# A change to a kernel

A Trainium2 kernel in raw Bass. Each change is traced through the code before it is run; then its result is given, and at the end why.

## The inputs

From the reference program:

~~~python
kernel_name = 'mk_flamingo_gated_d2_seqx_r8_19c38b'
~~~

The reference program's inputs, by name, type and shape:

~~~text
x: float32 [8, 128, 512]
ctx_4096: float32 [8, 128, 512]
mask_1x1xSxS2_ff0: float32 [1, 1, 128, 128]
g_xattn: float32 [2]
g_ffn: float32 [2]
L0_xattn_q_proj_w: float32 [4096, 512]
L0_xattn_k_proj_w: float32 [1024, 512]
L0_xattn_v_proj_w: float32 [1024, 512]
L0_xattn_o_proj_w: float32 [512, 4096]
L0_xattn_q_norm_w: float32 [128]
L0_xattn_k_norm_w: float32 [128]
L0_ffn_up: float32 [16, 32, 128]
L0_ffn_down: float32 [16, 128, 32]
L0_ffn_perm: int32 [512]
L1_xattn_Wt: float32 [128, 128]
L1_xattn_Wp: float32 [128, 128]
L1_xattn_Wg: float32 [128, 128]
L1_xattn_Wz: float32 [128, 16]
L1_xattn_gn_w: float32 [128]
L1_xattn_gn_b: float32 [128]
L1_ffn_gate_w: float32 [8, 512]
L1_ffn_gate_b: float32 [8]
L1_ffn_expert_w: float32 [8, 512, 512]
L1_ffn_expert_b: float32 [8, 512]
~~~

## The kernel

This version passes the check below. Parts that the changes do not touch are left out, as marked.

~~~python
from contextlib import ExitStack
import concourse.bass as bass
from concourse.bass import IndirectOffsetOnAxis
from concourse import mybir
F32 = mybir.dt.float32
F32R = mybir.dt.float32r
I32 = mybir.dt.int32
ALU = mybir.AluOpType
ACT = mybir.ActivationFunctionType
LN_EXP_SET = "natural_log_exp_and_others"
AX_X = mybir.AxisListType.X
P = 128
B = 8
# ... lines 14 to 17 left out
HG = 4
# ... lines 19 to 39 left out
def reached(eng, sem, value):
    if not (isinstance(value, int) and value <= 0):
        eng.wait_ge(sem, value)
# ... lines 43 to 46 left out
def newton_rsqrt(eng, sem, count, half, seed, tmp, out, three_halves):
    eng.tensor_tensor(tmp, seed, seed, ALU.mult).then_inc(sem, 1)
    eng.wait_ge(sem, count + 1)
    eng.tensor_tensor(tmp, tmp, half, ALU.mult).then_inc(sem, 1)
    eng.wait_ge(sem, count + 2)
    eng.tensor_tensor(tmp, three_halves[:, 0:tmp.shape[1]], tmp, ALU.subtract).then_inc(sem, 1)
    eng.wait_ge(sem, count + 3)
    return eng.tensor_tensor(out, seed, tmp, ALU.mult)
# ... lines 55 to 87 left out
def project_kv(nc, d, s, block):
    with ExitStack() as ctx:
# ... lines 90 to 125 left out
        v_copied = m.sem("v_copied")
# ... lines 127 to 142 left out
        def _(sp):
# ... lines 144 to 156 left out
            for i in range(NU):
# ... lines 158 to 167 left out
                else:
                    sp.wait_ge(v_copied, i - NK + 1)
# ... lines 170 to 182 left out
        def _(act):
# ... lines 184 to 192 left out
            for i in range(NU):
# ... lines 194 to 208 left out
                else:
# ... lines 210 to 213 left out
                    act.activation(v_st[:, i % 2, :], kv_ps[i % 3][:, :], ACT.Copy).then_inc(v_copied, 1)
# ... lines 215 to 308 left out
        def _(pe):
            for i in range(NU):
                w, b = divmod(i, B)
                if i >= 3:
                    if i - 3 < NK:
                        pe.wait_ge(k_scaled, i - 2)
                    else:
                        pe.wait_ge(v_copied, i - 2 - NK)
# ... lines 317 to 325 left out
                    last = pe.matmul(kv_ps[i % 3][:, :], ctx_hi[:, kt, tok], lo, start=False, stop=(kt == KT - 1))
                last.then_inc(kv_done, 1)
                if 2 <= i < NK + 2:
                    n = i - 2
                    if n == 0:
                        pe.wait_ge(small_ld, 16 * 5)
                    pe.wait_ge(k_scaled, n + 1)
                    reached(pe, kT_copied, n - 1)
                    for h in range(HG):
                        last = pe.transpose(kT_ps[n % 2][:, h * P:(h + 1) * P], k_sb[:, n % 2, h * P:(h + 1) * P],
                                            s.ident[:, :])
                    last.then_inc(kT_done, 1)
                if XT0 <= i < XT0 + B:
                    n = i - XT0
                    pe.wait_ge(xln_done, n + 1)
                    reached(pe, xT_lo_done, n - 1)
                    for kt in range(KT):
                        last = pe.transpose(xT_ps[n % 2][:, kt * P:(kt + 1) * P], xln[:, n % 2, kt * P:(kt + 1) * P],
                                            s.ident[:, :])
                    last.then_inc(xT_done, 1)
        s.kv_sems = m.sems
        s.first_ld, s.wo0_ld, s.kT_stored, s.gates_ready = first_ld, wo_ld, kT_stored, gates_ready
        s.kv_w_lo_done, s.kv_xT_lo_done, s.kT_copied, s.v_copied = w_lo_done, xT_lo_done, kT_copied, v_copied
def attention(nc, d, s, block):
    with ExitStack() as ctx:
        m = Mem(nc, ctx)
        wq_raw, wo_raw = s.w_raw[:, 0, :, :], s.w_raw[:, 1, :, :]
        odd_hi, odd_lo = s.at("odd_hi", [P, 2, KT, D], 80, F32R), s.at("odd_lo", [P, 2, KT, D], 96, F32R)
        mv, xln2 = s.mv, s.hid
        wq_hi, wo_hi = [[w[:, i, :, :] for w in (s.w_hi, odd_hi)] for i in range(2)]
        wq_lo, wo_lo = [[w[:, i, :, :] for w in (s.w_lo, odd_lo)] for i in range(2)]
        kT, v_raw, mask = s.kT, s.v_raw, s.mask
        v_hi = m.sb("v_hi", [P, 4, P], F32R)
        v_lo = m.sb("v_lo", [P, 4, P], F32R)
        sq = s.at("q_sq", [P, HG, HALF], 118)
        qT_sb = m.sb("qT_sb", [P, 2, HG, HALF])
        same = m.sb("same_row", [P, ROWS])
        picked = m.sb("picked", [P, HG * HB, ROWS])
        p_sb = m.sb("p_sb", [P, 2, D])
        pT_hi = m.sb("pT_hi", [P, D], F32R)
        pT_lo = m.sb("pT_lo", [P, D], F32R)
        oT_hi = m.sb("oT_hi", [P, D], F32R)
        oT_lo = m.sb("oT_lo", [P, D], F32R)
        ss = m.sb("q_ss", [P, 2, HG * HB])
        lnss = m.sb("q_lnss", [P, 2, HG * HB])
        seed = m.sb("q_seed", [P, 2, HG * HB])
        val = m.sb("q_val", [P, 2, HG * HB])
        tmp = m.sb("q_tmp", [P, 2, HG * HB])
        rstd = m.sb("q_rstd", [P, 2, HG * HB])
        nmax = m.sb("nmax", [P, 2, HG])
        psum_ = m.sb("prob_sum", [P, 2, HG])
        rsum = m.sb("rsum", [P, 2, HG])
        qeps = m.sb("qeps", [P, 1])
        three_halves = m.sb("three_halves_q", [P, HG * HB])
        qeps_set, three_halves_set = m.sem("qeps_set"), m.sem("three_halves_q_set")
        mT_done, mT_copied = m.sem("mT_done"), s.mT_copied
        wq_ld, wo_ld = m.sem("wq_ld"), m.sem("wo_ld")
        kT_ld = [m.sem(f"kT_ld{i}") for i in range(2)]
        v_ld = [m.sem(f"v_ld{i}") for i in range(2)]
        wq_hi_done, wo_hi_done = m.sem("wq_hi_done"), m.sem("wo_hi_done")
        wq_lo_done, wo_lo_done = m.sem("wq_lo_done"), m.sem("wo_lo_done")
        x_step, xval_done = m.sem("x1_step"), s.xval2_done
        xln_ln, xseed_done, xnewton, xrstd_done = s.xln2_ln, s.xseed2_done, s.xnewton2, s.xrstd2_done
        xln_done, xT_done, xT_copied = s.xln2_done, s.xT2_done, s.xT2_copied
        v_hi_done, v_lo_done = m.sem("v_hi_done"), m.sem("v_lo_done")
        q_done, squared = m.sem("q_done"), m.sem("q_squared")
        ss_done, same_done, picked_done = m.sem("ss_done"), m.sem("same_row_done"), m.sem("ss_picked")
        sumsq_done, ln_done, seed_done = m.sem("q_sumsq"), m.sem("q_ln"), m.sem("q_seeded")
        newton, rstd_done = m.sem("q_newton"), m.sem("q_rstd_done")
        half_done = m.sem("q_half_done")
        qT_copied = m.sem("qT_copied")
        s_done, masked, max_done = m.sem("s_done"), m.sem("masked"), m.sem("max_done")
        exp_done, rsum_done, p_done = m.sem("exp_done"), m.sem("rsum_done"), m.sem("p_done")
        pT_done, pT_hi_done, pT_lo_done = m.sem("pT_done"), m.sem("pT_hi_done"), m.sem("pT_lo_done")
        pv_done, oT_hi_done, oT_lo_done = m.sem("pv_done"), m.sem("oT_hi_done"), m.sem("oT_lo_done")
        o_done, acc_done = m.sem("o_done"), m.sem("acc_done")
        s.stage_sems = m.sems
        s.q_done, s.o_done, s.acc_done, s.pT_lo_done, s.oT_lo_done = q_done, o_done, acc_done, pT_lo_done, oT_lo_done
        xT_ps, z_ps = [s.ps[i] for i in (0, 1, 4, 5)], [s.ps[i] for i in (0, 3, 0, 1)]
        def after(u, b, g, last):
# ... lines 406 to 415 stand in the diff
            for b in range(2, B):
                step(-1, 1, b)
            for b in range(B):
                step(0, 0, b)
            with eng.Fori(0, (G - 4) // 2) as r:
                for b in range(B):
                    step(2 * r + 1, 1, b)
                for b in range(B):
                    step(2 * r + 2, 0, b)
            for g in range(G - 3, G):
                for b in range(B):
                    step(g, g % 2, b)
            for b in range(4):
                step(G, 0, b)
        LN2_LAST = {HB - 1: slice(0, HB), HB + 1: slice(HB, HB + 2), B - 1: slice(HB + 2, B)}
        C45 = LN2_LAST[HB + 1]
        def unit_of(b):
            return b // HB, b % HB, slice(b // HB * HALF, (b // HB + 1) * HALF)
        @block.sync
        def _(sp):
            def loads(g):
                def v_half(c):
                    reached(sp, v_hi_done, 8 * g - 4 + 4 * c)
                    reached(sp, v_lo_done, 8 * g - 4 + 4 * c)
                    sp.dma_start(v_raw[:, 4 * c:4 * c + 4, :], d.v_scr[g, :, 4 * c:4 * c + 4, :])\
                        .then_inc(v_ld[c], 16)
                def kT_half(c):
                    reached(sp, s_done, 8 * g - 4 + 4 * c)
                    sp.dma_start(kT[:, c * HALF:(c + 1) * HALF], d.kT_scr[g, :, c * HALF:(c + 1) * HALF])\
                        .then_inc(kT_ld[c], 16)
                reached(sp, wo_lo_done, 4 * g)
                sp.dma_start(wo_raw[:, :, :], d.wo[g, :, :, :]).then_inc(wo_ld, 16)
                if isinstance(g, int) and g == 1:
                    sp.dma_start(s.exp_b[:, :], d.exp_b).then_inc(s.exp_b_ld, 16)
                v_half(0)
                kT_half(0)
                if not (isinstance(g, int) and g == G - 1):
                    load_wq(g + 1)
                fill(g)
                v_half(1)
                kT_half(1)
            def load_wq(g):
                reached(sp, wq_lo_done, 4 * g - 4)
                sp.dma_start(wq_raw[:, :, :], d.wq[g, :, :, :]).then_inc(wq_ld, 16)
            def fill(e):
                sp.dma_start(d.sorted_x[e].rearrange("(p k) n -> p (k n)", p=P), d.empty).then_inc(s.filled, 16)
            sp.wait_ge(s.kv_w_lo_done, 5 * KT)
            load_wq(1)
            for q in range(2):
                sp.wait_ge(s.v_stored[q], 16 * B)
            loads(1)
            with sp.Fori(2, G - 1) as g:
                loads(g)
            loads(G - 1)
            for dst, src in ((s.gate_w[:, :, :], d.gate_w), (s.gate_b[:, :], d.gate_b), (s.eid[:, :], d.eid),
                             (s.rows_before[:, :], d.rows_before), (s.upto[:, :, :], d.upto), (s.base[:, :], d.base),
                             (s.extra_row[:, :], d.extra_row), (s.token[:, :], d.token), (s.fold[:, :], d.fold)):
                sp.dma_start(dst, src).then_inc(s.gate_ld, 16)
            fill(0)
            sp.wait_ge(s.exp_b_split, 2)
            sp.dma_start(d.exp_b2[0], s.exp_b_hi[:, :].bitcast(F32)).then_inc(s.exp_b_stored, 16)
            sp.dma_start(d.exp_b2[1], s.exp_b_lo[:, :].bitcast(F32)).then_inc(s.exp_b_stored, 16)
            sp.wait_ge(q_done, 8 * G - 8)
            sp.wait_ge(o_done, 8 * G - 8)
            sp.dma_start(s.ctx_nat[:, :, :], d.ctx).then_inc(s.ctx_nat_ld, 16)
        @block.scalar
        def _(act):
            act.wait_ge(s.first_ld[0], 48)
            act.wait_ge(s.wo0_ld, 16)
            act.wait_ge(qeps_set, 1)
            def oT_split(u, b, g, odd):
                act.wait_ge(pv_done, u + 1)
                reached(act, o_done, u)
                act.activation(oT_hi[:, :], oT_ps[:, :], ACT.Copy).then_inc(oT_hi_done, 1)
            def exps(u, b, g, odd):
                act.wait_ge(max_done, u + 1)
                for h in range(HG):
                    last = act.activation(p_sb[:, b % 2, h * P:(h + 1) * P], p_sb[:, b % 2, h * P:(h + 1) * P],
                                          ACT.Exp, bias=nmax[:, b % 2, h:h + 1],
                                          accum_out=psum_[:, b % 2, h:h + 1])
                last.then_inc(exp_done, 1)
            def qT_copy(u, b, g, odd):
                c, h, _ = unit_of(b)
                act.wait_ge(q_done, u + 1)
                reached(act, s_done, u - h - 4)
                act.activation(qT_sb[:, c, h, :], q_ps[b % 2][:, :], ACT.Copy).then_inc(qT_copied, 1)
            def square(u, b, g, odd):
                reached(act, ss_done, 2 * g + b // HG)
                act.activation(sq[:, b % HG, :], q_ps[b % 2][:, :], ACT.Square).then_inc(squared, 1)
            def pT_split(u, b, g, odd):
                act.wait_ge(pT_done, u + 1)
                reached(act, pv_done, u)
                act.activation(pT_hi[:, :], pT_ps[:, :], ACT.Copy).then_inc(pT_hi_done, 1)
            def wq_split(kt):
                def stage(u, b, g, odd):
                    if b or (isinstance(g, int) and g == 0):
                        return
                    act.wait_ge(wq_ld, 16 * g)
                    reached(act, q_done, 8 * g - 8)
                    act.activation(wq_hi[odd][:, kt, :], wq_raw[:, kt, :], ACT.Copy).then_inc(wq_hi_done, 1)
                return stage
            def wo_split(h):
                def stage(u, b, g, odd):
                    if b:
                        return
                    reached(act, wo_ld, 16 * g)
                    reached(act, o_done, 8 * g - 8)
                    act.activation(wo_hi[odd][:, h, :], wo_raw[:, h, :], ACT.Copy).then_inc(wo_hi_done, 1)
                return stage
            def v_split(u, b, g, odd):
                reached(act, v_ld[b // 4], 16 * g)
                reached(act, pv_done, u - 3)
                act.activation(v_hi[:, b % 4, :], v_raw[:, b, :], ACT.Copy).then_inc(v_hi_done, 1)
            def q_seed(u, b, g, odd):
                c, h, _ = unit_of(b)
                if h < HG - 1:
                    return
                act.wait_ge(sumsq_done, 2 * g + c + 1)
                reached(act, rstd_done, 2 * g + c - 1)
                act.activation(lnss[:, c, :], ss[:, c, :], ACT.Ln, bias=qeps[:, 0:1]).then_inc(ln_done, 1)
                act.wait_ge(ln_done, 2 * g + c + 1)
                act.activation(seed[:, c, :], lnss[:, c, :], ACT.Exp, scale=-0.5).then_inc(seed_done, 1)
            def split_bias(u, b, g, odd):
                if isinstance(g, int) and g == 0 and b == B - 2:
                    act.wait_ge(s.exp_b_ld, 16)
                    act.activation(s.exp_b_hi[:, :], s.exp_b[:, :], ACT.Copy).then_inc(s.exp_b_split, 1)
            def seed_ln2(u, b, g, odd):
                if after(u, b, g, HB - 1):
                    act.wait_ge(xval_done, 1)
                    act.activation(s.xtmp[:, 0:HB], s.xval[:, 0:HB], ACT.Ln, scale=2.0).then_inc(xln_ln, 1)
                    act.wait_ge(xln_ln, 1)
                    act.activation(s.xseed[:, 0:HB], s.xtmp[:, 0:HB], ACT.Exp, scale=-0.5).then_inc(xseed_done, 1)
            def seed_ln2_45(u, b, g, odd):
                if after(u, b, g, HB + 1):
                    act.wait_ge(xval_done, 2)
                    act.activation(s.xtmp[:, C45], s.xval[:, C45], ACT.Ln, scale=2.0).then_inc(xln_ln, 1)
                    act.wait_ge(xln_ln, 2)
                    act.activation(s.xseed[:, C45], s.xtmp[:, C45], ACT.Exp, scale=-0.5).then_inc(xseed_done, 1)
            def copy_xT4(u, b, g, odd):
                if after(u, b, g, HB + 1):
                    act.wait_ge(xT_done, HB + 1)
                    act.activation(s.xT2[:, :, HB * P:(HB + 1) * P], blocks(xT_ps[2][:, :]), ACT.Copy)\
                        .then_inc(xT_copied[1], 1)
            def copy_xT(u, b, g, odd):
                if after(u, b, g, HB - 1):
                    act.wait_ge(s.exp_b_stored, 32)
                    for n in (0, 1, 2):
                        act.wait_ge(xT_done, n + 1)
                        act.activation(s.xT2[:, :, n * P:(n + 1) * P], blocks(xT_ps[n][:, :]), ACT.Copy)\
                            .then_inc(xT_copied[1], 1)
            def copy_z(*bs):
                for n in bs:
                    act.wait_ge(s.z_done, n + 1)
                    act.activation(s.z[:, n, :], z_ps[n][:, :], ACT.Copy).then_inc(s.z_copied[1], 1)
            def copy_z01(u, b, g, odd):
                if after(u, b, g, B - 2):
                    copy_z(0, 1)
            def copy_z23(u, b, g, odd):
                if after(u, b, g, B - 1):
                    copy_z(2, 3)
            weights = [(wq_split(kt), 10 - kt) for kt in range(KT)] + [(wo_split(h), 4 - h) for h in range(HG)]
# ... lines 577 to 583 stand in the diff
                pool.wait_ge(v_hi_done, u + 1)
                pool.tensor_tensor(v_lo[:, b % 4, :], v_raw[:, b, :], v_hi[:, b % 4, :].bitcast(F32), ALU.subtract)\
                    .then_inc(v_lo_done, 1)
            def normalize(u, b, g, odd):
                pool.wait_ge(rsum_done, u + 1)
                pool.tensor_tensor(blocks(p_sb[:, b % 2, :]), blocks(p_sb[:, b % 2, :]),
                                   per_block(rsum[:, b % 2, :], P), ALU.mult).then_inc(p_done, 1)
            def wq_split(kt):
                def stage(u, b, g, odd):
                    if b or (isinstance(g, int) and g == 0):
                        return
                    pool.wait_ge(wq_hi_done, 4 * g - 3 + kt)
                    pool.tensor_tensor(wq_lo[odd][:, kt, :], wq_raw[:, kt, :], wq_hi[odd][:, kt, :].bitcast(F32),
                                       ALU.subtract).then_inc(wq_lo_done, 1)
                return stage
            def wo_split(h):
                def stage(u, b, g, odd):
                    if b:
                        return
                    pool.wait_ge(wo_hi_done, 4 * g + h + 1)
                    pool.tensor_tensor(wo_lo[odd][:, h, :], wo_raw[:, h, :], wo_hi[odd][:, h, :].bitcast(F32),
                                       ALU.subtract).then_inc(wo_lo_done, 1)
                return stage
            def q_rstd(u, b, g, odd):
                c, h, _ = unit_of(b)
                if h < HG - 1:
                    return
                pool.wait_ge(half_done, 2 * g + c + 1)
                pool.wait_ge(seed_done, 2 * g + c + 1)
                reached(pool, rstd_done, 2 * g + c)
                reached(pool, masked, u - 7)
                newton_rsqrt(pool, newton, 3 * (2 * g + c), val[:, c, :], seed[:, c, :], tmp[:, c, :],
                             rstd[:, c, :], three_halves).then_inc(rstd_done, 1)
            def normalise_x(n):
                pool.tensor_scalar(xln2[:, n, :], s.x[:, n, :], mv[:, n, 0:1], s.xrstd[:, n:n + 1],
                                   ALU.subtract, ALU.mult).then_inc(xln_done[0], 1)
            def rstd_ln2(u, b, g, odd):
                if after(u, b, g, HB - 1):
                    pool.wait_ge(xseed_done, 1)
                    newton_rsqrt(pool, xnewton, 0, s.xval[:, 0:HB], s.xseed[:, 0:HB], s.xtmp[:, 0:HB],
                                 s.xrstd[:, 0:HB], s.c15).then_inc(xrstd_done, 1)
                    pool.wait_ge(xrstd_done, 1)
                    pool.wait_ge(q_done, 8 * G - 8)
                    pool.wait_ge(o_done, 8 * G - 8)
                    for n in (0, 1):
                        normalise_x(n)
            def rstd_ln2_45(u, b, g, odd):
                if after(u, b, g, HB + 1):
                    pool.wait_ge(xseed_done, 2)
                    newton_rsqrt(pool, xnewton, 3, s.xval[:, C45], s.xseed[:, C45], s.xtmp[:, C45], s.xrstd[:, C45],
                                 s.c15).then_inc(xrstd_done, 1)
            pool.wait_ge(wq_ld, 16)
            pool.wait_ge(same_done, 1)
            pool.wait_ge(squared, 1)
            nc.clear_and_free_semaphores(s.kv_sems)
            pool.memset(three_halves[:, :], 1.5).then_inc(three_halves_set, 1)
            pool.wait_ge(three_halves_set, 1)
            weights = [(wq_split(kt), 10 - kt) for kt in range(KT)] + [(wo_split(h), 4 - h) for h in range(HG)]
            run(pool, weights + [(q_rstd, 4), (v_split, 2), (normalize, 0)],
                [(v_split, 2), (normalize, 0), (q_rstd, 4), (rstd_ln2, -3), (rstd_ln2_45, -3)])
        @block.vector
        def _(dve):
            for i in range(2):
                dve.wait_ge(s.kT_stored[i], 16 * B)
            dve.wait_ge(s.first_ld[2], 48)
            dve.wait_ge(s.gates_ready, 1)
            dve.memset(qeps[:, :], P * EPS).then_inc(qeps_set, 1)
            dve.memset(s.ones[:, :], 1.0).then_inc(s.ones_set, 1)
            dve.memset(s.gate_c[:, :, :], 0.0).then_inc(s.ones_set, 1)
            dve.memset(s.zero[:, :], 0.0).then_inc(s.ones_set, 1)
            dve.wait_ge(s.ones_set, 3)
            dve.tensor_copy(s.ones_r[:, :], s.ones[:, :]).then_inc(s.ones_set, 1)
            for k in range(EXTRA):
                dve.memset(s.steps[:, k:k + 1], float(P * (k + 1))).then_inc(s.ones_set, 1)
            dve.tensor_reduce(same[:, :], s.ident[:, :].rearrange("p (q t) -> p t q", t=ROWS), axis=AX_X, op=ALU.add)\
                .then_inc(same_done, 1)
            dve.wait_ge(same_done, 1)
            dve.wait_ge(mT_done, 1)
            dve.tensor_copy(s.mT[:, :], oT_ps[:, 0:P]).then_inc(mT_copied, 1)
            def oT_split(u, b, g, odd):
                dve.wait_ge(oT_hi_done, u + 1)
                dve.tensor_tensor(oT_lo[:, :], oT_ps[:, :], oT_hi[:, :].bitcast(F32), ALU.subtract)\
                    .then_inc(oT_lo_done, 1)
            def mask_max(u, b, g, odd):
                c, bb, _ = unit_of(b)
                dve.wait_ge(s_done, u + 1)
                if bb == 0:
                    dve.wait_ge(rstd_done, 2 * g + c + 1)
                reached(dve, pT_done, u - 1)
                for h in range(HG):
                    cols = slice(h * P, (h + 1) * P)
                    last = dve.scalar_tensor_tensor(out=p_sb[:, b % 2, cols], in0=s_ps[:, cols],
                                                    scalar=rstd[:, c, h * HB + bb:h * HB + bb + 1], in1=mask[:, :],
                                                    op0=ALU.mult, op1=ALU.add)
                last.then_inc(masked, 1)
                dve.wait_ge(masked, u + 1)
                dve.tensor_reduce(nmax[:, b % 2, :], blocks(p_sb[:, b % 2, :]), axis=AX_X, op=ALU.max,
                                  negate=True).then_inc(max_done, 1)
            def pick_sums(u, b, g, odd):
                c, h, _ = unit_of(b)
                if h < HG - 1:
                    return
                half = 2 * g + c
                dve.wait_ge(ss_done, half + 1)
                reached(dve, sumsq_done, half)
                dve.tensor_tensor(picked[:, :, :], blocks(ss_ps[:, :], HG * HB),
                                  same[:, :].unsqueeze(1).to_broadcast([P, HG * HB, ROWS]), ALU.mult).then_inc(picked_done, 1)
                dve.wait_ge(picked_done, half + 1)
                reached(dve, ln_done, half - 1)
                dve.tensor_reduce(ss[:, c, :], picked[:, :, :], axis=AX_X, op=ALU.add).then_inc(sumsq_done, 1)
            def q_half(u, b, g, odd):
                c, h, _ = unit_of(b)
                if h < HG - 1:
                    return
                dve.wait_ge(sumsq_done, 2 * g + c + 1)
                reached(dve, rstd_done, 2 * g + c - 1)
                dve.tensor_scalar(val[:, c, :], ss[:, c, :], 0.5, 0.5 * P * EPS, ALU.mult, ALU.add).then_inc(half_done, 1)
            def p_recip(u, b, g, odd):
                dve.wait_ge(exp_done, u + 1)
                reached(dve, p_done, u - 1)
                dve.reciprocal(rsum[:, b % 2, :], psum_[:, b % 2, :]).then_inc(rsum_done, 1)
            def pT_split(u, b, g, odd):
                dve.wait_ge(pT_hi_done, u + 1)
                dve.tensor_tensor(pT_lo[:, :], pT_ps[:, :], pT_hi[:, :].bitcast(F32), ALU.subtract)\
                    .then_inc(pT_lo_done, 1)
            def accumulate(u, b, g, odd):
                dve.wait_ge(o_done, u + 1)
                reached(dve, acc_done, u)
                dve.scalar_tensor_tensor(out=s.x[:, b, :], in0=o_ps[b % 2][:, :], scalar=s.tgates[:, 0:1],
                                         in1=s.x[:, b, :], op0=ALU.mult, op1=ALU.add).then_inc(acc_done, 1)
            def x_stats(u, b, g, odd):
                if isinstance(g, int) and g == G - 1:
                    dve.wait_ge(acc_done, u + 1)
                    layernorm_stats(dve, s, b, x_step, 2 * b).then_inc(x_step, 1)
                    if b in LN2_LAST:
                        layernorm_var(dve, s, x_step, 2 * (b + 1), LN2_LAST[b]).then_inc(xval_done, 1)
            def split_bias(u, b, g, odd):
                if isinstance(g, int) and g == 0 and b == B - 1:
                    dve.wait_ge(s.exp_b_split, 1)
                    dve.tensor_tensor(s.exp_b_lo[:, :], s.exp_b[:, :], s.exp_b_hi[:, :].bitcast(F32), ALU.subtract)\
                        .then_inc(s.exp_b_split, 1)
            def copy_xT(u, b, g, odd):
                if after(u, b, g, HB - 1):
                    dve.wait_ge(s.exp_b_stored, 32)
                    for n in (3,):
                        dve.wait_ge(xT_done, n + 1)
                        dve.tensor_copy(s.xT2[:, :, n * P:(n + 1) * P], blocks(xT_ps[n][:, :])).then_inc(xT_copied[0], 1)
            def normalise_ln2(u, b, g, odd):
                if after(u, b, g, HB - 1):
                    dve.wait_ge(xrstd_done, 1)
                    dve.wait_ge(q_done, 8 * G - 8)
                    dve.wait_ge(o_done, 8 * G - 8)
                    for n in (2, 3):
                        dve.tensor_scalar(xln2[:, n, :], s.x[:, n, :], mv[:, n, 0:1], s.xrstd[:, n:n + 1],
                                          ALU.subtract, ALU.mult).then_inc(xln_done[1], 1)
            def normalise_ln2_45(u, b, g, odd):
                if after(u, b, g, HB + 1):
                    dve.wait_ge(xrstd_done, 2)
                    for n in (HB, HB + 1):
                        dve.tensor_scalar(xln2[:, n, :], s.x[:, n, :], mv[:, n, 0:1], s.xrstd[:, n:n + 1],
                                          ALU.subtract, ALU.mult).then_inc(xln_done[1], 1)
            def copy_xT5(u, b, g, odd):
                if after(u, b, g, HB + 1):
                    dve.wait_ge(xT_done, HB + 2)
                    dve.tensor_copy(s.xT2[:, :, (HB + 1) * P:(HB + 2) * P], blocks(xT_ps[3][:, :])).then_inc(xT_copied[0], 1)
# ... lines 749 to 755 stand in the diff
                c, bb, _ = unit_of(b)
                pe.wait_ge(qT_copied, u - bb + HG)
                if bb == 0:
                    reached(pe, kT_ld[c], 16 * g)
                reached(pe, masked, u)
                for h in range(HG):
                    last = pe.matmul(s_ps[:, h * P:(h + 1) * P], qT_sb[:, c, h, bb * P:(bb + 1) * P],
                                     kT[:, b * P:(b + 1) * P], start=True, stop=True)
# ... lines 764 to 769 stand in the diff
                for kt in range(KT):
                    if b == 0 and not (isinstance(g, int) and g == 0):
                        pe.wait_ge(wq_lo_done, 4 * g - 3 + kt)
                    hi, lo = wq_hi[odd][:, kt, head], wq_lo[odd][:, kt, head]
                    xh, xl = s.xT_hi[:, kt, toks], s.xT_lo[:, kt, toks]
                    pe.matmul(q_ps[b % 2][:, :], hi, xh, start=(kt == 0), stop=False)
                    pe.matmul(q_ps[b % 2][:, :], hi, xl, start=False, stop=False)
                    last = pe.matmul(q_ps[b % 2][:, :], lo, xh, start=False, stop=(kt == KT - 1))
                last.then_inc(q_done, 1)
            def sum_squares(u, b, g, odd):
                if b % HG < HG - 1:
                    return
                pe.wait_ge(squared, u + 1)
                pe.wait_ge(s.ones_set, 1)
                reached(pe, picked_done, 2 * g + b // HG)
                heads = sq.rearrange("p h (b q t) -> p h b q t", q=P // ROWS, t=ROWS)
                for q in range(P // ROWS):
                    last = pe.matmul(ss_ps[q * ROWS:(q + 1) * ROWS, :], s.ones[:, 0:ROWS], heads[:, :, :, q, :],
                                     start=True, stop=True)
                last.then_inc(ss_done, 1)
            def p_transpose(u, b, g, odd):
                pe.wait_ge(p_done, u + 1)
                reached(pe, pT_lo_done, u)
                for h in range(HG):
                    last = pe.transpose(pT_ps[:, h * P:(h + 1) * P], p_sb[:, b % 2, h * P:(h + 1) * P],
                                        s.ident[:, :])
                last.then_inc(pT_done, 1)
            def o_proj(u, b, g, odd):
                pe.wait_ge(oT_lo_done, u + 1)
                reached(pe, acc_done, u - 1)
                if after(u, b, g, B - 3):
                    pe.wait_ge(s.z_copied[1], 2)
                for h in range(HG):
                    if b == 0:
                        pe.wait_ge(wo_lo_done, 4 * g + h + 1)
                    oh, ol = oT_hi[:, h * P:(h + 1) * P], oT_lo[:, h * P:(h + 1) * P]
                    pe.matmul(o_ps[b % 2][:, :], oh, wo_hi[odd][:, h, :], start=(h == 0), stop=False)
                    pe.matmul(o_ps[b % 2][:, :], ol, wo_hi[odd][:, h, :], start=False, stop=False)
                    last = pe.matmul(o_ps[b % 2][:, :], oh, wo_lo[odd][:, h, :], start=False, stop=(h == HG - 1))
                last.then_inc(o_done, 1)
            def values(u, b, g, odd):
                pe.wait_ge(pT_lo_done, u + 1)
                pe.wait_ge(v_lo_done, u + 1)
                if isinstance(u, int) and u == 0:
                    pe.wait_ge(mT_copied, 1)
                reached(pe, oT_lo_done, u)
                pe.matmul(oT_ps[:, :], v_hi[:, b % 4, :], pT_hi[:, :], start=True, stop=False)
                pe.matmul(oT_ps[:, :], v_lo[:, b % 4, :], pT_hi[:, :], start=False, stop=False)
                pe.matmul(oT_ps[:, :], v_hi[:, b % 4, :], pT_lo[:, :], start=False, stop=True).then_inc(pv_done, 1)
            def transpose_x(u, b, g, odd):
                if after(u, b, g, HB - 1):
                    pe.wait_ge(s.z_copied[1], 1)
                    pe.wait_ge(squared, UNITS)
                    pe.wait_ge(qT_copied, UNITS)
                    pe.wait_ge(picked_done, UNITS // HG)
                    pe.wait_ge(masked, UNITS)
                    for n in range(HB):
                        pe.wait_ge(xln_done[n // 2], n % 2 + 1)
                        for kt in range(KT):
                            last = pe.transpose(xT_ps[n][:, kt * P:(kt + 1) * P], xln2[:, n, kt * P:(kt + 1) * P],
                                                s.ident[:, :])
                        last.then_inc(xT_done, 1)
            def transpose_x45(u, b, g, odd):
                if after(u, b, g, HB + 1):
                    pe.wait_ge(xT_copied[1], 3)
                    pe.wait_ge(xT_copied[0], 1)
                    for n in (HB, HB + 1):
                        pe.wait_ge(xln_done[1], n - 1)
                        for kt in range(KT):
                            last = pe.transpose(xT_ps[n - 2][:, kt * P:(kt + 1) * P], xln2[:, n, kt * P:(kt + 1) * P],
                                                s.ident[:, :])
                        last.then_inc(xT_done, 1)
            def z_product(n):
                pe.matmul(z_ps[n][:, :], s.mT[:, :], s.ctx_nat[:, n, :], start=True, stop=True).then_inc(s.z_done, 1)
            def z01(u, b, g, odd):
                if after(u, b, g, B - 2):
                    pe.wait_ge(s.ctx_nat_ld, 16)
                    pe.wait_ge(squared, UNITS)
                    pe.wait_ge(qT_copied, UNITS)
                    pe.wait_ge(acc_done, u - 2)
                    z_product(0)
                    z_product(1)
            def z2(u, b, g, odd):
                if after(u, b, g, B - 1):
                    pe.wait_ge(xT_copied[1], 1)
                    z_product(2)
            def z3(u, b, g, odd):
                if after(u, b, g, B - 1):
                    pe.wait_ge(xT_copied[1], 2)
                    z_product(3)
            pe.wait_ge(s.first_ld[1], 48)
            pe.wait_ge(s.kv_w_lo_done, 5 * KT)
            pe.wait_ge(s.kv_xT_lo_done, B)
# ... lines 863 to 869 stand in the diff
def middle(nc, d, s, block):
    with ExitStack() as ctx:
        m = Mem(nc, ctx)
        mv, xval, xseed, xtmp, xrstd = s.mv, s.xval, s.xseed, s.xtmp, s.xrstd
        xshift = m.sb("xshift3", [P, B])
        hid, xln2 = s.hid, s.hid
        xT, yU, xg, yT = s.xT2, s.yU, s.xg, s.yT
        mT = s.mT
        zbn = m.sb("zbn", [P, B, 6])
        xln3, negm, yvar, yu = (m.sb(n, [P, B]) for n in ("xln3_ln", "neg_mean3", "yvar", "yu"))
        dev = m.sb("dev", [P, B])
        ctx_res, xln, prod = s.ctx_res, s.xln3, s.prod
        row, att, yval = m.sb("att_row", [P, B]), m.sb("att", [P, B]), m.sb("yval", [P, B])
        yln, yseed, ytmp, yrstd = (m.sb(n, [P, B]) for n in ("yln", "yseed", "ytmp", "yrstd"))
        xval_done, xln_ln, xseed_done = s.xval2_done, s.xln2_ln, s.xseed2_done
        newton, xrstd_done = s.xnewton2, s.xrstd2_done
        xln_done, xT_done, xT_copied = s.xln2_done, s.xT2_done, s.xT2_copied
        ctx_nat_ld = s.ctx_nat_ld
        xT_stored = [m.sem(f"xT2_stored{c}") for c in range(3)]
        gathered = [m.sem(f"xg_gathered{n}") for n in range(3 * KT)]
        up_done, gelu_done, down_done = m.sem("up_done"), m.sem("gelu_done"), m.sem("down_done")
        yT_copied = m.sem("yT_copied")
        scattered = [m.sem(f"yT_scattered{c}") for c in range(3)]
        yU_ld = [m.sem(f"yU_ld{i}") for i in range(3)]
        z_done, z_copied = s.z_done, s.z_copied
        g_done, g_copied = m.sem("g_done"), m.sem("g_copied")
        zbn_done, zmv_done, gmean_done = m.sem("zbn_done"), m.sem("zmv_done"), m.sem("gmean_done")
        dev_step, gvar_done, gvar_copied = m.sem("dev_step"), m.sem("gvar_done"), m.sem("gvar_copied")
        col_step = m.sem("col_step")
        y_done, x_done, xval3_done = m.sem("y_done"), m.sem("x2_done"), m.sem("xval3_done")
        bn_done, mv_done = m.sem("bn3_done"), m.sem("mv3_done")
        xln3_ln, xseed3_done, xrstd3_done = m.sem("xln3_ln"), m.sem("xseed3_done"), m.sem("xrstd3_done")
        newton4, negm_done = m.sem("newton_y"), m.sem("neg_mean3_done")
        newton3, xshift3_done, xln3_done = m.sem("newton3"), m.sem("xshift3_done"), m.sem("xln3_done")
        p_done, row_done, att_done = m.sem("pp_done"), m.sem("row_done"), m.sem("att_done")
        att_step, yval_done = m.sem("att_step"), m.sem("yval_done")
        yln_done, yseed_done, yrstd_done = m.sem("yln_done"), m.sem("yseed_done"), m.sem("yrstd_done")
        res_done, ctx_scaled, centred = m.sem("res_done"), m.sem("ctx_scaled"), m.sem("centred")
        s.res_done, s.centred, s.row_done, s.p_done, s.att_done = res_done, centred, row_done, p_done, att_done
        s.g_copied3, s.yrstd_done, s.xln3_done = g_copied, yrstd_done, xln3_done
        xT_ps, z_ps = {6: s.ps[0], 7: s.ps[1]}, {4: s.ps[6], 5: s.ps[7], 6: s.ps[2], 7: s.ps[3]}
        up_ps = [s.pairs[i] for i in (3, 2, 1)]
        yT_ps, g_ps = s.ps[0:2], s.ps[6:8]
        y_ps, p_ps, sm_ps = [s.ps[i] for i in (0, 2, 3)], [s.ps[i] for i in (4, 5, 0, 2)], s.ps[1]
        att_ps = s.ps[6]
        PACKS = 3 * KT
        C67 = slice(HB + 2, B)
        def pack(k):
            if k < KT:
                return k, slice(0, HALF)
            q, jt = divmod(k - KT, KT)
            return jt, slice(HALF + q * QTOK, HALF + (q + 1) * QTOK)
        def hidden(k, j):
            if k < KT:
                return hid[:, 4 * (k % 2) + 2 * j:4 * (k % 2) + 2 * j + 2, :]
            return hid[:, 2 * (k % 4):2 * (k % 4) + 2, :].rearrange("p a (c n) -> p (a c) n", n=QTOK)[:, 2 * j:2 * j + 2, :]
        def hidden_free(k):
            return 0 if k < 2 else k - 1 if k < KT else (k - KT) // 2 + 3 if k < 2 * KT else k - 3
        @block.sync
        def _(sp):
            for pair in range(HB):
                c = (0, 0, 1, 2)[pair]
                by_act, by_dve = ((2, 0), (3, 1), (4, 2), (0, 4))[pair]
                reached(sp, xT_copied[1], by_act)
                reached(sp, xT_copied[0], by_dve)
                lo = THIRDS[c][0] * P
                tok = slice(pair * QTOK, (pair + 1) * QTOK)
                sp.dma_start(d.xT_scr[c][:, tok.start - lo:tok.stop - lo].rearrange("(k p) n -> p k n", p=P),
                             xT[:, :, tok]).then_inc(xT_stored[c], 16)
            for c, (lo, hi) in enumerate(THIRDS):
                sp.wait_ge(scattered[c], 16 * KT)
                sp.dma_start(yU[:, :, lo * P:hi * P], d.yT_scr[c].rearrange("(k p) n -> p k n", p=P))\
                    .then_inc(yU_ld[c], 16)
            for e in (6, 7):
                sp.dma_start(s.exp_w[:, e, :, :], d.exp_w[e]).then_inc(s.exp_ld[e // 2], 16)
            sp.wait_ge(y_done, B)
            for e in (4, 5, 0, 1, 2, 3):
                sp.dma_start(s.exp_w[:, e, :, :], d.exp_w[e]).then_inc(s.exp_ld[e // 2], 16)
        @block.scalar
        def _(act):
# ... lines 950 to 1065 left out
        def _(dve):
# ... lines 1067 to 1072 left out
            def copy_xT(b):
# ... lines 1074 to 1089 left out
            copy_xT(6)
            copy_xT(7)
# ... lines 1092 to 1252 left out
def experts(nc, d, s, block):
    with ExitStack() as ctx:
# ... lines 1255 to 1291 left out
        def run(stages):
            last = max(-ahead for _, ahead in stages)
            first = max(ahead for _, ahead in stages)
            for i in range(-first, TILES + last):
                for stage, ahead in stages:
                    if 0 <= i + ahead < TILES:
                        stage(i + ahead)
# ... lines 1299 to 1319 left out
        def _(act):
# ... lines 1321 to 1366 left out
            run([(normalise, 2), (split_x, 1), (split_next_w, 3)])
# ... lines 1368 to 1396 left out
        def _(dve):
# ... lines 1398 to 1538 left out
            run([(split_x, 1), (add_y, -1), (split_next_w, 2)])
        @block.tensor
        def _(pe):
# ... lines 1542 to 1627 left out
            run([(transpose_tile, 1), (multiply, 0)])
class Names:
    pass
def flamingo(nc, a, out):
# ... lines 1632 to 1660 left out
    with ExitStack() as ctx:
# ... lines 1662 to 1710 left out
        with ExitStack() as stage:
            with ExitStack() as weights:
                w = Mem(nc, weights)
# ... lines 1714 to 1716 left out
                block = stage.enter_context(nc.Block())
# ... lines 1718 to 1783 left out
~~~

## The check

Each version is built for the chip and then run in the instruction-level simulator with its race detector on. The run must end, and the outputs must be finite and agree with the reference within bounds. A version can fail by a data race, a semaphore race, a deadlock, NaN or inf, wrong values, a read of memory that it has not written, or a refusal by the build. The simulator fills memory that was never written with NaN and refuses most reads of bytes that still belong to an earlier tile.

## Change 1, to the kernel above

~~~diff
--- before.py
+++ after.py
@@ -406,10 +406,11 @@
             return isinstance(g, int) and g == G - 1 and b == last
         q_ps, o_ps = s.ps[0:2], s.ps[2:4]
         ss_ps, s_ps, pT_ps, oT_ps = s.ps[4], s.ps[5], s.ps[6], s.ps[7]
-        def run(eng, stages, last_stages):
+        def run(eng, stages, last_stages, second=()):
             def step(g, odd, b):
                 last = isinstance(g, int) and 8 * g + b >= UNITS - QAHEAD
-                for stage, ahead in last_stages if last else stages:
+                fill = second and isinstance(g, int) and 8 * g + b == 1
+                for stage, ahead in last_stages if last else second if fill else stages:
                     u = 8 * g + b + ahead
                     if not isinstance(u, int) or 0 <= u < UNITS:
                         stage(u, (b + ahead) % B, g + (b + ahead) // B, (odd + (b + ahead) // B) % 2)
@@ -577,7 +578,8 @@
             run(act, [(oT_split, -2), (qT_copy, 5), (square, 5)] + weights
                 + [(exps, 0), (q_seed, 4), (pT_split, -1), (v_split, 2), (split_bias, 0)],
                 [(oT_split, -2), (qT_copy, 5), (square, 5), (pT_split, -1), (v_split, 2), (exps, 0), (q_seed, 4), (copy_z01, 0),
-                 (copy_xT, -4), (copy_z23, -2), (seed_ln2, -3), (seed_ln2_45, -3), (copy_xT4, -4)])
+                 (copy_xT, -4), (copy_z23, -2), (seed_ln2, -3), (seed_ln2_45, -3), (copy_xT4, -4)],
+                [(qT_copy, 5), (square, 5)] + weights + [(pT_split, -1), (exps, 0), (v_split, 2)])
         @block.gpsimd
         def _(pool):
             def v_split(u, b, g, odd):
@@ -749,7 +751,8 @@
             run(dve, [(oT_split, -2), (mask_max, 0), (pick_sums, 4), (q_half, 4), (p_recip, 0), (pT_split, -1),
                       (accumulate, -2), (x_stats, -2), (split_bias, 0)],
                 [(oT_split, -2), (mask_max, 0), (normalise_ln2, -4), (pT_split, -1), (pick_sums, 4), (q_half, 4),
-                 (p_recip, 0), (normalise_ln2_45, -3), (copy_xT5, -4), (accumulate, -2), (copy_xT, -4), (x_stats, -2)])
+                 (p_recip, 0), (normalise_ln2_45, -3), (copy_xT5, -4), (accumulate, -2), (copy_xT, -4), (x_stats, -2)],
+                [(mask_max, 0), (pT_split, -1), (p_recip, 0)])
         @block.tensor
         def _(pe):
             def scores(u, b, g, odd):
@@ -764,6 +767,8 @@
                 last.then_inc(s_done, 1)
             def q_proj(u, b, g, odd):
                 c, h, toks = unit_of(b)
+                if isinstance(u, int) and u == 1:
+                    pe.wait_ge(s.v_copied, 2 * B)
                 reached(pe, qT_copied, u - 1)
                 reached(pe, squared, u - 1)
                 head = slice(h * P, (h + 1) * P)
@@ -863,7 +868,7 @@
             pe.wait_ge(s.kT_copied, 2 * B)
             pe.wait_ge(s.mid_ld, 16 * 10)
             pe.matmul(oT_ps[:, 0:P], s.wt[:, :], s.wzT[:, :], start=True, stop=True).then_inc(mT_done, 1)
-            pe.wait_ge(s.v_copied, 2 * B)
+            pe.wait_ge(s.v_copied, 2 * B - 1)
             run(pe, [(scores, 0), (sum_squares, 4), (q_proj, 6), (p_transpose, -1), (o_proj, -2), (values, -1)],
                 [(scores, 0), (sum_squares, 4), (z01, 0), (p_transpose, -1), (z2, -1), (transpose_x45, -4), (o_proj, -2),
                  (transpose_x, -4), (values, -1), (z3, -1)])
~~~

### Trace

1. The diff, in order.
   - `run` gains `second=()`. A step with integer `g` and `8 * g + b == 1` uses that list.
   - The act call gets a second list: qT_copy, square, weights, pT_split, exps, v_split. It touches qT_sb, sq, wq_hi, pT_hi, p_sb, psum_ and v_hi.
   - The dve call gets mask_max, pT_split, p_recip. It touches p_sb, nmax, pT_lo and rsum.
   - `q_proj` gains `pe.wait_ge(s.v_copied, 2 * B)` at `u == 1`, ahead of its writes to `s.ps[1]`.
   - The PE wait before `run` falls from `2 * B` = 16 to 15.

2. When does `fill` hold? The trips are `step(-1, 1, b)` for b = 2..7, `step(0, 0, b)`, the Fori and the tail. At g = -1 the sum is -6..-1. At g = 0, b = 1 it is 1. In the Fori `g` is no int. From G - 3 on, the sums are far larger. So exactly one trip changes, and `second=()` leaves PE and pool as they were.

3. Does the act list drop work at that trip? oT_split would have u = -1, which is outside the range. q_seed has u = 5, so by `unit_of` (c = 1, h = 1) it returns. split_bias wants b = 6 and sees b = 1. What remains is the same work, with pT_split(0) moved ahead of exps(1). On dve, oT_split, accumulate and x_stats have u = -1, pick_sums and q_half return at u = 5, and split_bias wants b = 7. There pT_split(0) moves ahead of p_recip(1). No increment is lost.

4. Could the new order deadlock? act pT_split(0) waits `pT_done` 1. PE trip 1 runs scores(1), q_proj(7), p_transpose(0), values(0).
   - scores(1) needs `qT_copied` 4 and `masked` 1, both from earlier trips.
   - q_proj(7) needs `qT_copied` 6 and `squared` 6, given by act's u = 5 work at trip 0.
   - p_transpose(0) needs `p_done` 1, which comes from exps(0), p_recip(0) and normalize(0) of trip 0.
   - dve mask_max(1) needs `s_done` 2 from scores(1), and then pT_split(0) needs `pT_hi_done` 1 from act.
   - act exps(1) needs `max_done` 2, already given by mask_max(1). p_recip(1) then needs `exp_done` 2.
   - Pool v_split(3) needs `v_hi_done` 4, which act issues after exps(1), and normalize(1) follows it.
   
   Every wait points backward, so there is no cycle.

5. Do the moved accesses lose an ordering? exps(2) overwrites `psum_[:, 0, :]`. It waits `max_done` 3, and mask_max(2) waits `pT_done` 1, which follows normalize(0) and hence p_recip(0). mask_max(3) overwrites `p_sb[:, 1]` and `nmax[:, 1]` after `pT_done` 2, which follows exps(1). p_transpose(1) overwrites `pT_ps` only after `pT_lo_done` 1, past both readers. act and dve read that bank in turn through `pT_hi_done`. The reorder is sound.

6. Does the smaller PE wait expose a bank? The V copies read `kv_ps[i % 3]`. K and V each have 16 units, so NU is 32 by the counts used. With `v_copied` at 15, the copy of unit 31 out of `kv_ps[1]` may still be running. The first PSUM write after the wait is q_proj(0), at g = -1, b = 2, into `s.ps[0]`. The binding of `kv_ps` is in left-out lines; if its three entries are `s.ps[0:3]`, unit 31 sits in `s.ps[1]`. q_proj(1), at b = 3, is the first write there and now carries the full wait of 16. PSUM collisions between engines go by bank and quadrant in the Trainium skill's PSUM page, so distinct banks are clean. On the printed lines nothing fails here.

7. `v_copied` has another life. project_kv makes it with `m.sem("v_copied")` and sets `s.kv_sems = m.sems`. In attention the pool runs:
   `pool.wait_ge(wq_ld, 16)`, `pool.wait_ge(same_done, 1)`, `pool.wait_ge(squared, 1)`, `nc.clear_and_free_semaphores(s.kv_sems)`.
   Is every wait on a kv semaphore still ahead of that clear?

8. Before the change, PE's last wait on it was `pe.wait_ge(s.v_copied, 2 * B)` ahead of `run`. `squared` reaches 1 through square(0) on act, behind qT_copy(0), which waits `q_done` 1. That is incremented by q_proj(0), queued on PE after the wait. So `squared` >= 1 proved that PE had passed every kv wait, including `kv_w_lo_done`, `kv_xT_lo_done` and `kT_copied`.

9. After the change, the wait for 16 stands at the head of q_proj(1), one trip behind q_proj(0). The chain to the clear is q_proj(0), `q_done` 1, qT_copy(0), square(0), `squared` 1, clear. None of it passes through PE's later wait. Could another gate order it? `wq_ld` 16 comes from sp after `s.kv_w_lo_done` and the load. `same_done` comes from dve after `kT_stored`, `first_ld` and `gates_ready`. Neither depends on PE reaching q_proj(1), so the clear and the wait for 16 are unordered.

10. What does that do? If PE passes the wait early, the values are right: act's sixteenth copy precedes square(0) on act's in-order queue, so the count is 16 before the clear. If the clear comes first, the count is 0 and PE sits at the wait for good, since no later increment of that use exists. In ordinary timing PE reaches the wait soon after issuing q_proj(0), while the clear needs two act instructions plus the pool's gates, so a hang is unlikely. The detector judges ordering, and an unordered clear against a wait is there on every schedule.

11. Weighing: the reordered act and dve lists close on their waits, and the bank overlap is covered by the delayed wait. The remaining fault is the pool's clear of `v_copied`, gated by `squared` >= 1, with PE's wait for 16 no longer behind that gate. The forecast is a semaphore race, with a hang only as the rarer timing of the same fault.

Verdict before the run: it fails with a semaphore race (chance of passing: 5 in 100).

### Result

The version failed with a semaphore race.

~~~text
SemaphoreRace: Pool (I-2850) clears semaphore 153:v_copied from 16 to 0 and is not ordered after PE (I-4577)'s wait for it >= 16, which this update can make false again: on hardware the wait may pass before that, after it, or never.
~~~

## Trying a fix

Steps 8 and 9 found this: Pool's clear of 153:v_copied (I-2850) is gated by `squared` 1, while PE's wait for 16 (I-4577) stands in q_proj(1). The gate must follow that wait; `squared` 2 does, through `q_done` 2, and keeps the delayed wait.

~~~diff
--- before.py
+++ after.py
@@ -637,5 +637,5 @@
             pool.wait_ge(wq_ld, 16)
             pool.wait_ge(same_done, 1)
-            pool.wait_ge(squared, 1)
+            pool.wait_ge(squared, 2)
             nc.clear_and_free_semaphores(s.kv_sems)
             pool.memset(three_halves[:, :], 1.5).then_inc(three_halves_set, 1)
~~~

`squared` 2 comes from square(1), behind qT_copy(1), which waits `q_done` 2; q_proj(1) gives that after PE's wait for 16. The new risk is a deadlock from holding the pool longer. Up to square(1), PE's `reached` counts are not positive and act runs no stage that waits on attention's pool work, so none closes. A hidden fault in the left-out bank bindings remains possible. Chance of passing: 91 in 100.

The patched version passed the check.

The run confirms that the longer gate clears the race without a deadlock in the simulator; the patched version was not run on a chip. It cures the fault: the clear now follows PE's delayed wait. The pool's clear and the work behind it now also wait for square(1). Before the patch the clear was gated by `wq_ld` 16 and `same_done` 1 as well as by `squared` 1, but neither of those follows PE's delayed wait. Both new lists and the wait of 15 stay, though no run tested either alone.

## Why change 1 failed

The deciding rule is the message's: a clear must be ordered after any wait that it can make false. Before the change the full wait stood ahead of `run`, so one count of `squared` proved that PE had passed it. If the clear came first on a chip, PE would wait with no printed later increment of that use (not run).

The trace in hindsight. The forecast was right. Steps 7 to 9 decided it: they follow the semaphore into `s.kv_sems` and compare the gate's chain with the new place of the wait. Step 6 rested on the left-out binding of `kv_ps`, and it says so; its numbers recount (31 % 3 = 1, q_proj(1) at b = 3). The first run stopped on the semaphore race, but the patched version, which keeps the reordered lists and the wait of 15, passed, so the simulator found no fault in those lists or in that wait.

To carry over. When a wait is moved later on one engine, check every clear of that semaphore on another engine, and recount whether the gate before the clear still implies that the wait has passed.
